# A change to a kernel

A Trainium2 kernel in raw Bass. Each change is traced through the code before it is run; then its result is given, and at the end why.

## The inputs

The reference program's inputs, by name, type and shape:

~~~text
x: float32 [6250, 256]
src: int32 [106250]
dst: int32 [106250]
edge_type_8: int32 [106250]
L0_gnn_w0: float32 [256, 256]
L0_gnn_w1: float32 [256, 256]
L1_gnn_W: float32 [8, 256, 256]
L1_gnn_attn_src: float32 [8, 32]
L1_gnn_attn_dst: float32 [8, 32]
~~~

## The kernel

This version passes the check below. Parts that the changes do not touch are left out, as marked.

~~~python
from contextlib import ExitStack
import concourse.bass as bass
from concourse import mybir
P = 128
F32 = mybir.dt.float32
BF16 = mybir.dt.bfloat16
I32 = mybir.dt.int32
I16 = mybir.dt.int16
ALU = mybir.AluOpType
ACT = mybir.ActivationFunctionType
X = mybir.AxisListType.X
BIG = 1.0e30
# ... lines 13 to 15 left out
SLOPE = 0.2
def graph_layers(nc, x, xT, src, dst, etype, w0, w1, W, WT, attn_src, attn_dst, out):
    N, D = x.shape
    E = src.shape[0]
    R = W.shape[0]
    H, HD = attn_src.shape
    DC = D // P
    NT = -(-N // P) + 1
    NP_ = NT * P
    ET = -(-E // P)
    TAIL = E - (ET - 1) * P
    B = P // H
    NB = -(-(ET + NT - 2) // B)
    STEPS = B * NB
    BLK = -(-STEPS // P)
    KP = BLK * P
# ... lines 32 to 34 left out
    AW = D + H
    NACC = 4
    KW = 2 * P + 2
    SLOTS = B + 1
    assert D == H * HD and B * H == P
    def dram(name, shape, dt):
        return nc.dram_tensor(name, shape, dt, kind="Internal").ap()
    edge_rows_d = dram("edge_rows_d", [KP, 4 * P], F32)
    step_rows_d = dram("step_rows_d", [KP, P], I16)
    step_tile_d = dram("step_tile_d", [KP], I32)
    sums_d = [dram(f"sums_d{u}", [NP_, D], F32) for u in range(NACC)]
    ha_d = dram("ha_d", [NP_, R * AW], F32)
    x1_d = dram("x1_d", [NP_, D], F32)
    kl_d = dram("kl_d", [KP * H, KW], F32)
# ... lines 49 to 54 stand in the diff
        def sem(name):
            return ctx.enter_context(nc.semaphore(name))
        HALF = DC * NP_
        nodes = sb("nodes", [P, NT * AW], F32)
        region = sb("region", [P, 2 * HALF], F32)
        ZW = 4864 + NT * RH
        edge_z = sb("edge_z", [P, ZW], F32)
        type_t = sb("type_t", [P, KP], F32)
        local_t = sb("local_t", [P, KP], F32)
        idx_t = sb("idx_t", [P, KP], I32)
        ident = sb("ident", [P, P], F32)
        iota_row = sb("iota_row", [P, P], F32)
        before = sb("before", [P, P], BF16)
        nfeat = sb("nfeat", [P, P], BF16)
        pick = sb("pick", [P, H * SLOTS], F32)
# ... lines 70 to 73 left out
        idx_slot = sb("idx_slot", [P, 2, B], I32)
        ps = ctx.enter_context(nc.psum_tensor("ps", [P, 8, 512], F32))
        assert D * NT <= HALF
        def view(base, at, *shape):
            n = 1
            for s in shape:
                n *= s
            v = base[:, at:at + n]
            names = "abcd"[:len(shape)]
            if len(shape) > 1:
                v = v.rearrange(f"p ({' '.join(names)}) -> p {' '.join(names)}",
                                **{k: s for k, s in zip(names, shape)})
            return v
        o = 0
        rows_i = view(nodes, o, 3, BLK, P).bitcast(I32); o += 3 * BLK * P
        rows_f = view(nodes, o, BLK, 4 * P); o += BLK * 4 * P
        step_f = view(nodes, o, BLK, 4 * P); o += BLK * 4 * P
        firsts = view(nodes, o, KP); o += KP
        cmp = view(nodes, o, KP); o += KP
        step_local = view(nodes, o, BLK, P); o += BLK * P
        assert o <= NT * D
        o = 0
        dm = view(nodes, o, BLK, P + 1); o += BLK * (P + 1)
        valid = view(nodes, o, BLK, P); o += BLK * P
        kl_rows = view(nodes, o, BLK, KW); o += BLK * KW
# ... lines 99 to 104 stand in the diff
        w_nat = view(region, HALF + NT * D - R * DC * D, R, DC, D)
        SPLIT = (NT - R * DC) // 2
        o = 2 * KP + 2 * DC * D
        step16 = view(edge_z, o, BLK * P // 2).bitcast(I16).rearrange("p (b e) -> p b e", b=BLK); o += BLK * P
        misc = view(edge_z, o, 512); o += 512
        xs0 = [view(edge_z, o + DC * P * h, DC, P) for h in range(2)]; o += 2 * DC * P
        assert o <= ZW
# ... lines 112 to 130 left out
        tile_row = sb("tile_row", [1, KP], I32)
        wab = sb("wab", [P, DC, 2 * RH], F32)
        xT_sb = view(region, 0, DC, NP_)
        y_sb = view(region, HALF, NT * D)
        o = 0
        src_t = view(edge_z, o, KP); o += KP
        trash_t = view(edge_z, o, KP); o += KP
        w0_sb = view(edge_z, o, DC, D); o += DC * D
        w1_sb = view(edge_z, o, DC, D); o += DC * D
        eq = [view(edge_z, o + 256 * h, 256).bitcast(BF16).rearrange("p (u e) -> p u e", u=4) for h in range(2)]; o += 512
        onehot = [view(edge_z, o + 256 * h, 256).bitcast(BF16).rearrange("p (u e) -> p u e", u=4) for h in range(2)]; o += 512
        counts = [view(edge_z, o + 512 * h, 4, P) for h in range(2)]; o += 1024
        xs = [view(edge_z, o + DC * P * h, DC, P) for h in range(2)]; o += 2 * DC * P
        sums = [sb("sums0", [P, 4, D], F32)]
        zeros = sums[0][:, :, :].rearrange("p u n -> p (u n)")[:, 0:NZ]
        sums.append(view(edge_z, o, 4, D)); o += 4 * D
        eqj = view(edge_z, o, 2 * P).bitcast(BF16).rearrange("p (u e) -> p u e", u=4); o += 2 * P
# ... lines 148 to 151 left out
        parts = [view(region, HALF + 2 * NACC * D * h, NACC, 2, D) for h in range(2)]
        o = HALF + 4 * NACC * D
        wT_sb = view(region, o, DC, R * D); o += DC * R * D
        h_out = [view(region, o + R * AW * h, R, AW) for h in range(2)]; o += 2 * R * AW
        assert o <= 2 * HALF
        xts = [view(edge_z, 2 * DC * P * h, 2, DC, P) for h in range(2)]
        o = 2 * KP
        assert 4 * DC * P + 2 * D <= o
        xn = [view(edge_z, 4 * DC * P, 2, D), view(edge_z, o + DC * D, 2, D)]; o += 2 * DC * D
        x2t = [view(edge_z, o + 2 * DC * P * h, DC, 2 * P) for h in range(2)]; o += 4 * DC * P
        tmp = [view(edge_z, o + 2 * D * h, 2, D) for h in range(2)]; o += 4 * D
        b_sb = view(edge_z, o, NT * RH); o += NT * RH
# ... lines 164 to 168 left out
        acc = view(nodes, 0, NT * AW)
        o = 0
        rows = [view(region, o + B * AW * s, B, AW) for s in range(4)]; o += 4 * B * AW
        sel = [view(region, o + 4 * P * q, 4, P) for q in range(4)]; o += 16 * P
        apart = [view(region, o + 4 * P * h, 4, P) for h in range(2)]; o += 8 * P
        feat = [view(region, o + B * P // 2 * h, B * P // 2).bitcast(BF16) for h in range(2)]; o += B * P
        st = [view(region, o + 4 * P * h, 4, P) for h in range(2)]; o += 8 * P
# ... lines 176 to 193 stand in the diff
        hm = view(edge_z, o, 1); o += 1
        inits = view(edge_z, o, 2); o += 2
        top = view(edge_z, o, H); o += H
        drop = view(edge_z, o, H); o += H
        factor = view(edge_z, o, H); o += H
        fm = view(edge_z, o, H); o += H
        assert o <= 4864
        o = 0
        den = view(region, o, 2, 2, H); o += 4 * H
        res = [view(region, o + 2 * D * h, 2, D) for h in range(2)]; o += 4 * D
        fin = [view(region, o + D * h, D) for h in range(2)]; o += 2 * D
        x1_back = [sums[0][:, 2 * h:2 * h + 2, :] for h in range(2)]
# ... lines 206 to 215 stand in the diff
            fin_made""".split()
# ... lines 217 to 226 stand in the diff
         fin_made) = [sem(n) for n in names]
        row_in = [sem(f"row_in{h}") for h in range(2)]
        x0_x = [sem(f"x0_x{h}") for h in range(2)]
        parts_in = [sem(f"parts_in{h}") for h in range(2)]
# ... lines 231 to 236 stand in the diff
        scattered = [[sem(f"scattered{h}{u}") for u in range(4)] for h in range(2)]
        gath = [[sem(f"gath{s}{q}") for q in range(4)] for s in range(4)]
        block = ctx.enter_context(nc.Block())
        ds = bass.ds
        NQ = STEPS // 4
        ITN = NT // 2
        ITS = NB
        assert NT % 2 == 0 and NT < ITS
        SU = {}
        def rows_left(eng, h, times):
            if isinstance(times, int) and times <= 0:
# ... lines 248 to 250 left out
        def read_tiles(eng, at, n):
            regs = [eng.alloc_register(f"tile{k}_{nc.next_id()}") for k in range(n)]
            eng.load(regs, tile_row[0:1, ds(at, n)])
            return [eng.snap(r, min_val=0, max_val=NT - 1) for r in regs]
        def in_pairs(eng, first, end, body):
            with eng.Fori(0, (end - first) // 2) as i:
# ... lines 257 to 260 left out
        def ring(s, turn, by):
            return (s + by) % 4, turn + (s + by) // 4
        def is_batch(b):
            return not isinstance(b, int) or 0 <= b < NB
        def in_batches(eng, body):
            for i in range(-1, NB + 1):
                body(i, i % 4, i // 4)
        @block.vector
        def _(v):
# ... lines 270 to 332 left out
            for b in range(BLK):
                v.wait_ge(tables_ps, b + 1)
                v.tensor_copy(local_t[:, b * P:b * P + P], ps[:, 2 + b % 2, 0:P]).then_inc(local_out, 1)
# ... lines 336 to 351 left out
            def match_sources(it):
                for q in range(4):
                    h, g, k = q % 2, 4 * it + q, 16 * it + 4 * q
                    v.wait_ge(counts_made, g + 1)
                    v.tensor_tensor(onehot[h], iota_row[:, :].unsqueeze(1).to_broadcast([P, 4, P]),
                                    local_t[:, ds(k, 4)].unsqueeze(2).to_broadcast([P, 4, P]), ALU.is_equal)
                    v.wait_ge(row_in[h], 16 * (2 * it + q // 2 + 1))
                    for u in range(4):
                        last = v.tensor_scalar(eq[h][:, u, :], row16[h][:, u, :], src_t[:, ds(k + u, 1)],
                                               None, ALU.is_equal)
                    last.then_inc(onehots, 1)
                    v.wait_ge(onehots, g + 1)
                    for u in range(4):
                        last = v.tensor_tensor_reduce(out=eqj[:, u, :], in0=eq[h][:, u, :], in1=before[:, :], scale=1.0,
                                                      scalar=0.0, op0=ALU.mult, op1=ALU.add,
                                                      accum_out=dup[:, 4 * h + u:4 * h + u + 1])
                    last.then_inc(eq_used, 1)
                    v.wait_ge(eq_used, g + 3)
                    v.scalar_tensor_tensor(out=dup2[:, 4 * h:4 * h + 4], in0=dup[:, 4 * h:4 * h + 4], scalar=1.0,
                                           in1=trash_t[:, ds(k, 4)], op0=ALU.min,
                                           op1=ALU.mult).then_inc(dup_scaled, 1)
                    v.wait_ge(dup_scaled, g + 1)
                    rows_left(v, h, 2 * it + q // 2 - 1)
                    v.tensor_tensor(idx_slot[:, 0, 4 * q:4 * q + 4], dup2[:, 4 * h:4 * h + 4],
                                    src_t[:, ds(k, 4)], ALU.add).then_inc(slots_ready, 1)
# ... lines 377 to 388 left out
            def square_digits():
# ... lines 390 to 399 left out
                do(v.scalar_tensor_tensor(out=c[:, 0:1], in0=ident[:, 1:2], scalar=-2.0, in1=c[:, 0:1],
                                          op0=ALU.mult, op1=ALU.add))
                do(v.tensor_tensor(c[:, 0:1], c[:, 0:1], ident[:, 4:5], ALU.add))
                do(v.tensor_scalar(c[:, 1:2], ident[:, 2:3], 4.0, None, ALU.mult))
                do(v.tensor_scalar(c[:, 2:3], ident[:, 3:4], -2.0 * P, None, ALU.mult))
                do(v.tensor_scalar(c[:, 3:4], ident[:, 4:5], -2.0, None, ALU.mult))
                do(v.tensor_scalar(nf, iota_row[:, :], c[:, 1:2], c[:, 0:1], ALU.mult, ALU.add))
                do(v.tensor_scalar(nd, ni, 7, None, ALU.logical_shift_right))
                do(v.tensor_copy(nh, nd))
                do(v.scalar_tensor_tensor(out=nf, in0=nh, scalar=c[:, 2:3], in1=nf, op0=ALU.mult, op1=ALU.add))
                do(v.tensor_scalar(nd, ni, P - 1, None, ALU.bitwise_and))
                do(v.tensor_copy(nh, nd))
                do(v.scalar_tensor_tensor(out=nfeat[:, :], in0=nh, scalar=c[:, 3:4], in1=nf, op0=ALU.mult, op1=ALU.add))
            def borders():
                v.wait_ge(lasts_io, 16 * 3)
                keep, lead = kl_rows[:, :, 0:P], kl_rows[:, :, P + 2:KW]
                do(v.tensor_tensor(keep, dm[:, :, 1:P + 1], dm[:, :, 0:P], ALU.is_equal))
                do(v.tensor_tensor(lead, dm[:, :, 1:P + 1], dm[:, :, 0:1].to_broadcast([P, BLK, P]), ALU.is_equal))
                do(v.tensor_tensor(keep, keep, valid, ALU.mult))
                SU["firsts_kept"] = n[0]
                do(v.tensor_tensor(lead, lead, valid, ALU.mult))
# ... lines 421 to 425 left out
                do(v.scalar_tensor_tensor(out=pj[:, 2:3], in0=pj[:, 0:1], scalar=float(SLOTS), in1=pj[:, 1:2],
                                          op0=ALU.mult, op1=ALU.add))
                for h in range(H):
                    last = v.tensor_scalar(pick[:, h * SLOTS:(h + 1) * SLOTS], iota_row[:, 0:SLOTS], float(h * SLOTS),
                                           pj[:, 2:3], ALU.add, ALU.is_equal)
                do(last)
            def whole_steps():
                v.wait_ge(firsts_io, 16 * 3)
# ... lines 434 to 439 stand in the diff
            square_digits()
            match_sources(2)
            borders()
# ... lines 443 to 449 stand in the diff
            for h in range(2):
                rows_left(v, h, 2 * ITS)
            v.sem_inc(parts_used, 2)
            v.sem_inc(x0_used, 2)
            v.sem_inc(xn_made, 4)
            for h in range(2):
                v.sem_inc(x1_kept[h], 16)
            def normalise(it, par, turns):
# ... lines 458 to 460 left out
                for h in range(2):
                    v.tensor_scalar(xn[par][:, h, :], tmp[par][:, h, :], moments[par][:, h, 0:1],
                                    rstd[par][:, h:h + 1], ALU.subtract, ALU.mult).then_inc(xn_made, 1)
            def node_sums(it, par, turns):
# ... lines 465 to 467 left out
                v.tensor_tensor(x1, sums_of[:, 0, :, :], sums_of[:, 1, :, :], ALU.add).then_inc(halves_made, 1)
                if not (isinstance(it, int) and it == 0):
# ... lines 470 to 472 left out
                v.tensor_tensor(x1, x1, sums_of[:, 2, :, :], ALU.add).then_inc(parts_used, 1)
                v.wait_ge(x0_ps, it + 3)
                v.wait_ge(parts_used, it + 3)
                v.tensor_tensor(x1, ps[:, par, :].rearrange("p (t n) -> p t n", t=2), x1, ALU.add).then_inc(x0_used, 1)
                v.wait_ge(x0_used, it + 3)
                v.scalar_tensor_tensor(out=x1, in0=x1, scalar=0.0,
                                       in1=nodes[:, ds(2 * it * D, 2 * D)].rearrange("p (t n) -> p t n", t=2),
                                       op0=ALU.max, op1=ALU.add).then_inc(relu_made, 1)
# ... lines 481 to 488 left out
                v.tensor_scalar(veps[par][:, :], moments[par][:, :, 1], LN_EPS, None, ALU.add).then_inc(veps_made, 1)
# ... lines 490 to 499 left out
            v.memset(lev, 0.0).then_inc(begun, 1)
            v.wait_ge(begun, 1)
            v.wait_ge(acc_zero, 1)
            v.sem_inc(b_made, 2)
            v.sem_inc(prod_made, 2)
# ... lines 505 to 508 left out
            def prepare(b, s, q):
                g = 4 * b + q
                if q == 0:
                    v.tensor_tensor(tmask[s % 2], type_t[:, ds(B * b, B)].unsqueeze(2).to_broadcast([P, B, R]),
                                    iota8[:, :].unsqueeze(1).to_broadcast([P, B, R]), ALU.is_equal).then_inc(mask_made, 1)
                    v.wait_ge(mask_made, b + 1)
                v.wait_ge(b_made, g + 3)
                v.tensor_tensor(prod[q % 2], ps[:, 5 + q % 2, 0:4 * RH]
                                .rearrange("p (u h r) -> p u h r", u=4, h=H),
                                tmask[s % 2][:, 4 * q:4 * q + 4, :].unsqueeze(2).to_broadcast([P, 4, H, R]),
                                ALU.mult).then_inc(prod_made, 1)
                v.wait_ge(prod_made, g + 3)
                v.tensor_reduce(bsel[s % 2][:, 4 * q:4 * q + 4, :], prod[q % 2], X, ALU.add).then_inc(bsel_made, 1)
            def weigh(b, s, q):
                if q == 0:
                    v.wait_ge(w_ready, b + 1)
                v.tensor_tensor(rows[s][:, 4 * q:4 * q + 4, 0:D].rearrange("p u (h d) -> p u h d", h=H),
                                rows[s][:, 4 * q:4 * q + 4, 0:D].rearrange("p u (h d) -> p u h d", h=H),
                                rows[s][:, 4 * q:4 * q + 4, D:AW].unsqueeze(3).to_broadcast([P, 4, H, HD]),
                                ALU.mult).then_inc(msgs, 1)
            def add_sums(b, q, tile):
                for u in range(4):
                    at = B * b + 4 * q + u
# ... lines 532 to 535 left out
                    v.tensor_tensor(acc[:, ds(tile[u] * AW, AW)], ps[:, u, 0:AW], acc[:, ds(tile[u] * AW, AW)],
                                    ALU.add).then_inc(added, 1)
            def rescale(b, tile):
                v.wait_ge(fm_ps, b + 1)
                v.wait_ge(added, B * b + 4)
                by = ps[:, 6, 4 * RH:4 * RH + H]
                sums_at = acc[:, ds(tile * AW, D)].rearrange("p (h d) -> p h d", h=H)
                den_at = acc[:, ds(tile * AW + D, H)]
                v.scalar_tensor_tensor(out=sums_at, in0=by.unsqueeze(2).to_broadcast([P, H, HD]), scalar=1.0,
                                       in1=sums_at, op0=ALU.add, op1=ALU.mult).then_inc(scaled, 1)
                v.scalar_tensor_tensor(out=den_at, in0=by, scalar=1.0, in1=den_at,
                                       op0=ALU.add, op1=ALU.mult).then_inc(scaled, 1)
            tile_regs = [v.alloc_register(f"sum_tile{k}") for k in range(B)]
            def batch(i, s, t):
# ... lines 550 to 553 left out
                if a:
                    if older:
                        v.load(tile_regs, tile_row[0:1, ds(B * i - B - 4, B)])
                        tile = [v.snap(r, min_val=0, max_val=NT - 1) for r in tile_regs]
                    else:
                        v.load(tile_regs[4:], tile_row[0:1, ds(B * i - B, B - 4)])
                        tile = [None] * 4 + [v.snap(r, min_val=0, max_val=NT - 1) for r in tile_regs[4:]]
                    weigh(i - 1, was, 0)
                    if older:
# ... lines 563 to 571 stand in the diff
                    v.wait_ge(sloped, i + 1)
                    turn = (4 * t + s) // 2 if isinstance(t, int) else 2 * t + s // 2
                    v.wait_ge(kl_in[h], 16 * (turn + 1))
                    v.tensor_tensor_scan(run, kl[h][:, 0:P], s_row[h], 0.0, ALU.mult, ALU.max).then_inc(run_made, 1)
                    v.tensor_tensor_reduce(out=led, in0=kl[h][:, P + 2:KW], in1=s_row[h], scale=1.0, scalar=0.0,
                                           op0=ALU.mult, op1=ALU.max, accum_out=hm).then_inc(hm_made, 1)
                if p:
                    prepare(i + 1, s + 1, 0)
                if a:
                    add_sums(i - 1, 0, tile[4:8])
# ... lines 582 to 590 stand in the diff
                if c:
                    v.wait_ge(swept, 2 * i + 2)
                    for n, ends in enumerate((fore.rearrange("p h k -> p (h k)"), back[:, 1:H * SLOTS + 1])):
# ... lines 594 to 600 stand in the diff
                    prepare(i + 1, s + 1, 1)
                if a:
                    add_sums(i - 1, 1, tile[8:12])
                if c:
                    v.wait_ge(picked_made, 2 * i + 2)
                    v.tensor_tensor_scan(peak, kl[h][:, 0:P], s_row[h], inits[:, 0:1], ALU.mult,
                                         ALU.max).then_inc(fore_made, 1)
                    v.wait_ge(drop_made, 2 * i + 1)
                    v.tensor_tensor(drop, carry, top, ALU.subtract).then_inc(drop_made, 1)
                    v.wait_ge(fore_made, i + 1)
                    v.tensor_tensor_scan(peak[:, ::-1], kl[h][:, 1:P + 1][:, ::-1], peak[:, ::-1], inits[:, 1:2],
                                         ALU.mult, ALU.max).then_inc(peaked, 1)
                if a:
                    weigh(i - 1, was, 3)
                if c:
                    v.wait_ge(peaked, i + 3)
                    v.tensor_tensor(s_row[h], s_row[h], peak, ALU.subtract).then_inc(shifted, 1)
                    v.wait_ge(drop_made, 2 * i + 2)
                    v.tensor_copy(carry, fore[:, :, B]).then_inc(carry_kept, 1)
# ... lines 620 to 625 left out
                if c:
                    v.wait_ge(factors, i + 1)
                    v.tensor_scalar(fm, factor, 1.0, ident[:, 0:1], ALU.subtract, ALU.mult).then_inc(fm_made, 1)
            in_batches(v, batch)
            add_sums(NB - 1, 3, read_tiles(v, STEPS - 4, 4))
# ... lines 631 to 634 left out
            def finish(it, par):
                v.wait_ge(frstd_made, it + 1)
                for h in range(2):
                    v.wait_ge(stored[h], 16 * (it + 1))
                    v.tensor_scalar(fin[h], res[par][:, h, :], moments[par][:, h, 0:1], rstd[par][:, h:h + 1],
                                    ALU.subtract, ALU.mult).then_inc(fin_made, 1)
            def residual_sums(it, par, turns):
                x2 = res[par]
                two = acc[:, ds(2 * it * AW, 2 * AW)].rearrange("p (t n) -> p t n", t=2)
                v.tensor_scalar(den[:, 0, :, :], two[:, :, D:AW], DEN_EPS, None, ALU.add).then_inc(den_made, 1)
# ... lines 645 to 648 left out
                v.tensor_tensor(x2.rearrange("p t (h d) -> p t h d", h=H),
                                two[:, :, 0:D].rearrange("p t (h d) -> p t h d", h=H),
                                den[:, 1, :, :].unsqueeze(3).to_broadcast([P, 2, H, HD]), ALU.mult).then_inc(res_made, 1)
# ... lines 652 to 655 left out
                v.tensor_tensor(x2, x2, x1_back[par], ALU.add).then_inc(sum_made, 1)
# ... lines 657 to 664 left out
                v.tensor_scalar(veps[par][:, :], moments[par][:, :, 1], LN_EPS, None, ALU.add).then_inc(fveps_made, 1)
# ... lines 666 to 669 left out
        def _(sp):
# ... lines 671 to 681 left out
            for a, att in enumerate((attn_src, attn_dst)):
                sp.dma_start(acol[:, a, :], att.rearrange("h d -> (h d)").rearrange("(c p) -> p c", p=P),
                             allow_slow_non_contiguous=True).then_inc(weights_in, 16)
            sp.dma_start(w_nat, W.rearrange("r (c p) f -> p r c f", p=P)).then_inc(weights_in, 16)
            sp.wait_ge(setup, SU["rows"])
            sp.dma_start(edge_rows_d.rearrange("(b p) n -> p b n", p=P), rows_f).then_inc(rows_stored, 16)
            sp.wait_ge(pads_set, 4)
            def zero_sums(u):
                sp.dma_start(sums_d[u].rearrange("(p n) w -> p (n w)", p=P).rearrange("p (a n) -> p a n", n=NZ),
                             zeros.unsqueeze(1).to_broadcast([P, HALF // NZ, NZ])).then_inc(zeroed, 16)
            zero_sums(0)
            sp.wait_ge(setup, SU["tiles"])
            sp.dma_start(step_tile_d.rearrange("(b p) -> p b", p=P), j_i[:, 0:BLK],
                         allow_slow_non_contiguous=True).then_inc(steps_stored, 16)
# ... lines 696 to 704 left out
            def source_rows(it):
                for q in range(4):
                    sp.wait_ge(eq_used, 4 * it + q + 1)
                    sp.dma_start(row16[q % 2][:, :, :],
                                 step_rows_d[ds(16 * it + 4 * q, 4), :].partition_broadcast(P)).then_inc(row_in[q % 2], 16)
            source_rows(0)
            sp.wait_ge(setup, SU["end"])
            sp.wait_ge(tables_out, BLK)
            source_rows(1)
            sp.wait_ge(setup, SU["lasts"])
            sp.dma_start(last_d[0:1].rearrange("(a n) -> a n", a=1), dm[0:1, 0, 0:1]).then_inc(lasts_io, 16)
            sp.dma_start(last_d[1:1 + KP].rearrange("(b p) -> p b", p=P), dm[:, :, P],
                         allow_slow_non_contiguous=True).then_inc(lasts_io, 16)
            sp.wait_ge(lasts_io, 32)
            sp.dma_start(dm[:, :, 0], last_d[0:KP].rearrange("(b p) -> p b", p=P),
                         allow_slow_non_contiguous=True).then_inc(lasts_io, 16)
            source_rows(2)
            sp.wait_ge(setup, SU["feats"])
            for a in range(3):
                sp.dma_start(feat_d[a, :].rearrange("(b p e) -> p b e", p=P, e=P), feats[a]).then_inc(feat_kept, 16)
            source_rows(3)
            sp.wait_ge(setup, SU["firsts_kept"])
            sp.dma_start(first_d[KP:KP + 1].rearrange("(a n) -> a n", a=1), dm[0:1, 0, 0:1]).then_inc(firsts_io, 16)
            sp.dma_start(first_d[0:KP].rearrange("(b p) -> p b", p=P), kl_rows[:, :, 0],
                         allow_slow_non_contiguous=True).then_inc(firsts_io, 16)
            sp.wait_ge(firsts_io, 32)
            sp.dma_start(kl_rows[:, :, P], first_d[1:KP + 1].rearrange("(b p) -> p b", p=P),
                         allow_slow_non_contiguous=True).then_inc(firsts_io, 16)
            source_rows(4)
            source_rows(5)
# ... lines 735 to 750 stand in the diff
            for h in range(2):
                rows_left(sp, h, 2 * ITS)
            def load_nodes(it, par, turns):
                sp.wait_ge(parts_used, it + 1)
                for u in range(NACC):
                    sp.dma_start(parts[par][:, u, :, :], sums_d[u][ds(2 * it * P, 2 * P), :]
                                 .rearrange("(t p) n -> p t n", p=P)).then_inc(parts_in[par], 16)
                sp.wait_ge(x0_ps, it + 1)
                sp.dma_start(x2t[par], xT_sb[:, :, ds(2 * it * P, 2 * P)]).then_inc(x0_x[par], 16)
            def keep_nodes(it, par):
                sp.wait_ge(xn_made, 2 * it + 6)
                sp.dma_start(x1_d[ds(2 * it * P, 2 * P), :].rearrange("(t p) n -> p t n", p=P),
# ... lines 763 to 767 left out
            load_nodes(1, 1, 0)
            in_pairs(sp, 2, ITN, node_pair)
            keep_nodes(ITN - 2, (ITN - 2) % 2)
            keep_nodes(ITN - 1, (ITN - 1) % 2)
            sp.wait_ge(begun, 1)
            def load_steps(b, par):
                sp.wait_ge(st_ps, 4 * b + 4)
# ... lines 775 to 780 stand in the diff
                sp.dma_start(x1_back[par], x1_d[ds(2 * it * P, 2 * P), :]
                             .rearrange("(t p) n -> p t n", p=P)).then_inc(x1_in[par], 16)
            def store_out(it):
                for h in range(2):
                    sp.wait_ge(fin_made, 2 * it + h + 5)
                    sp.dma_start(out[ds((2 * it + h) * P, P), :], fin[h]).then_inc(stored[h], 16)
            load_x1(0, 0)
# ... lines 788 to 798 left out
        def _(g):
# ... lines 800 to 803 left out
            for b in range(BLK):
                g.indirect_dma_start(step_f[:, b, :], None, edge_rows_d,
                                     bass.IndirectOffsetOnAxis(ap=i_i[:, b:b + 1], axis=0),
                                     bounds_check=KP - 1, oob_is_err=True).then_inc(step_rows, 16)
            node_bound = g.snap(g.to_reg(NP_ - 1))
            row_bound = g.snap(g.to_reg(NP_ * R - 1))
            def scatter(it):
                for q in range(4):
# ... lines 812 to 814 left out
                    for u in range(4):
# ... lines 816 to 818 left out
                        g.indirect_dma_start(sums_d[u],
                                             bass.IndirectOffsetOnAxis(ap=idx_slot[:, 0, 4 * q + u:4 * q + u + 1], axis=0),
                                             sums[h][:, u, :], None, bounds_check=node_bound, oob_is_err=True,
                                             compute_op=ALU.add).then_inc(scattered[h][u], 16)
# ... lines 823 to 826 left out
            def add_parts(it, par, turns):
                two = parts[par][:, 2:4, :, :]
                g.wait_ge(parts_in[par], 16 * NACC * (turns + 1))
                g.tensor_tensor(two[:, 0, :, :], two[:, 0, :, :], two[:, 1, :, :], ALU.add).then_inc(pooled, 1)
# ... lines 831 to 842 left out
            def gather(b, s):
                g.wait_ge(idx_ready, b + 1)
                for q in range(4):
                    g.wait_ge(segs, B * b + 4 * q + 4)
                    g.sem_inc(pool_turns, 1)
                    for u in range(4):
                        k = 4 * q + u
                        g.indirect_dma_start(rows[s][:, k, :], None, ha_rows,
                                             bass.IndirectOffsetOnAxis(ap=idx_slot[:, s % 2, k:k + 1], axis=0),
                                             bounds_check=row_bound, oob_is_err=True).then_inc(gath[s][q], 16)
            g.wait_ge(begun, 1)
# ... lines 854 to 863 left out
        def _(a):
# ... lines 865 to 867 left out
            def copy_x(it):
                for h in range(2):
                    a.wait_ge(y_ps, 2 * it + h + 1)
                    a.copy(xs0[h], xT_sb[:, :, ds((2 * it + h) * P, P)]).then_inc(y_x, 1)
            def copy_y(it):
                for h in range(2):
                    a.wait_ge(y_ps, 2 * it + h + 3)
                    a.copy(y_sb[:, ds((2 * it + h) * D, D)], ps[:, h, 0:D]).then_inc(y_done, 1)
# ... lines 876 to 884 left out
            for b in range(BLK):
# ... lines 886 to 889 left out
                a.copy(src_t[:, cols], ps[:, b % 2, 0:P]).then_inc(tables_out, 1)
            a.sem_inc(counts_copied, 2)
            a.sem_inc(sums_copied, 2)
            def copy_sums(it, q):
# ... lines 894 to 896 left out
                a.copy(sums[h][:, :, :],
                       ps[:, 2 + 2 * h:4 + 2 * h, :].rearrange("p b (u n) -> p (b u) n", u=2)).then_inc(sums_copied, 1)
            def evacuate(it):
                for q in range(4):
                    a.wait_ge(counts_made, 4 * it + q + 3)
                    a.wait_ge(sums_made, 4 * it + q + 1)
                    a.copy(counts[q % 2], ps[:, q % 2, :].rearrange("p (u e) -> p u e", u=4)).then_inc(counts_copied, 1)
# ... lines 904 to 917 left out
            def copy_nodes(it, par):
                a.wait_ge(xt_ps, it + 3)
                a.copy(xts[par], ps[:, 2, :].rearrange("p (h c n) -> p h c n", h=2, c=DC)).then_inc(xts_made, 1)
            def copy_tables(it):
                for h in range(2):
                    tile = 2 * it + h
                    a.wait_ge(h_stored[h], 16 * (it + 1))
                    for q in range(4):
                        a.wait_ge(h_made, 4 * tile + q + 1)
                        a.copy(h_out[h][:, 2 * q:2 * q + 2, 0:D],
                               ps[:, 4 + q, :].rearrange("p (r n) -> p r n", r=2)).then_inc(h_copied, 1)
                    a.wait_ge(ab_ps, tile + 1)
                    a.copy(b_sb[:, ds(tile * RH, RH)], ps[:, 3, RH:2 * RH])
                    a.copy(h_out[h][:, :, D:AW],
                           ps[:, 3, 0:RH].rearrange("p (r n) -> p r n", r=R)).then_inc(ab_copied, 1)
                    a.wait_ge(h_copied, 4 * tile + 8)
                    a.wait_ge(ab_copied, tile + 2)
                    a.dma_start(ha_d[ds(tile * P, P), :], h_out[h].rearrange("p r w -> p (r w)")).then_inc(h_stored[h], 16)
# ... lines 936 to 943 left out
            def indices(b, par):
                a.copy(idx_slot[:, par, :], idx_t[:, ds(B * b, B)]).then_inc(idx_ready, 1)
            indices(0, 0)
            indices(1, 1)
            a.wait_ge(begun, 1)
            a.sem_inc(st_made, 1)
            def node_rows(b, q):
                g = 4 * b + q
                a.wait_ge(st_ps, g + 9)
                a.wait_ge(b_made, g + 1)
                a.activation(st[q % 2].rearrange("p u e -> p (u e)"), ps[:, 4, :], ACT.Relu).then_inc(st_made, 1)
            def distances(b, q):
                for u in range(4):
                    last = a.activation(apart[q % 2][:, u, :], iota_row[:, :], ACT.Abs,
                                        bias=local_t[:, ds(B * b + 4 * q + u, 1)], scale=-1.0)
                last.then_inc(aparts, 1)
            def one_hots(b, q):
                a.wait_ge(aparts, 4 * b + q + 1)
                a.wait_ge(segs, B * b + 4 * q + 52)
                a.activation(sel[q].rearrange("p u e -> p (u e)"), apart[q % 2].rearrange("p u e -> p (u e)"), ACT.Relu,
                             bias=ones[:, 0:1], scale=-1.0).then_inc(sel_made, 1)
            def batch(i, s, t):
# ... lines 966 to 974 stand in the diff
                    distances(i - 1, 1)
                if p:
# ... lines 977 to 985 stand in the diff
                    node_rows(i + 1, 1)
                if w:
# ... lines 988 to 996 stand in the diff
                    node_rows(i + 1, 2)
                if w:
                    one_hots(i - 1, 3)
                if c:
                    a.wait_ge(drop_made, 2 * i + 2)
                    a.activation(factor, drop, ACT.Exp).then_inc(factors, 1)
                if p:
                    node_rows(i + 1, 3)
                if c:
                    distances(i, 0)
                    a.wait_ge(shifted, i + 1)
                    a.activation(e_row, s_row[h], ACT.Exp).then_inc(exps, 1)
                    one_hots(i, 0)
                    a.wait_ge(w_turned, i + 1)
                    a.copy(rows[s][:, :, D:AW], ps[:, 7, 0:P].rearrange("p (k h) -> p k h", k=B)).then_inc(w_ready, 1)
            in_batches(a, batch)
        @block.tensor
        def _(t):
            t.wait_ge(setup, SU["firsts"])
            for b in range(BLK):
                mm = t.matmul(ps[:, 4 + b // 4, (b % 4) * P:(b % 4) * P + P], lhsT=cf[:, b:b + 1].to_broadcast([P, P]),
                              rhs=ident[:, :], start=True, stop=True)
# ... lines 1019 to 1021 left out
            def y_products(it):
                for h in range(2):
                    t.wait_ge(y_x, 2 * it + h + 1)
                    t.wait_ge(y_done, 2 * it + h + 1)
                    for c in range(DC):
                        mm = t.matmul(ps[:, h, 0:D], lhsT=xs0[h][:, c, :], rhs=w1_sb[:, c, :],
                                      start=(c == 0), stop=(c == DC - 1))
                    mm.then_inc(y_ps, 1)
            with t.Fori(0, SPLIT) as it:
# ... lines 1031 to 1127 left out
            t.wait_ge(begun, 1)
            t.sem_inc(st_ps, 8)
            t.sem_inc(segs, 64)
            tile_regs = [t.alloc_register(f"score_tile{k}") for k in range(B)]
            def node_rows(b, s, t4, q):
                g = 4 * b + q
                if q == 0:
                    turn = b // 2 if isinstance(b, int) else 2 * t4 + s // 2
                    t.wait_ge(feat_in[s % 2], 16 * (turn + 1))
                t.wait_ge(st_made, g + 1)
                t.matmul(ps[:, 4, :], lhsT=nfeat[:, :], rhs=feat[s % 2][:, 4 * P * q:4 * P * q + 4 * P],
                         start=True, stop=True).then_inc(st_ps, 1)
            def destination_scores(b, q, tile):
                g = 4 * b + q
                t.wait_ge(st_made, g + 2)
                t.wait_ge(prod_made, g + 1)
                if q == 1 and is_batch(b - 2):
                    t.wait_ge(scaled, 2 * b - 2)
                for u in range(4):
                    mm = t.matmul(ps[:, 5 + q % 2, RH * u:RH * u + RH], lhsT=st[q % 2][:, u, :],
                                  rhs=b_sb[:, ds(tile[4 * q + u] * RH, RH)], start=True, stop=True)
                mm.then_inc(b_made, 1)
            def sum_edges(b, s, q):
                t.wait_ge(msgs, 4 * b + q + 1)
                t.wait_ge(sel_made, 4 * b + q + 1)
                for u in range(4):
                    t.wait_ge(added, B * b + 4 * q + u + 1)
                    t.matmul(ps[:, u, 0:AW], lhsT=sel[q][:, u, :], rhs=rows[s][:, 4 * q + u, :],
                             start=True, stop=True).then_inc(segs, 1)
            def batch(i, s, t4):
# ... lines 1158 to 1161 left out
                if p:
                    t.load(tile_regs, tile_row[0:1, ds(B * i + B, B)])
                    tile = [t.snap(r, min_val=0, max_val=NT - 1) for r in tile_regs]
                    node_rows(i + 1, nxt, t4n, 0)
                if w:
                    t.wait_ge(fm_made, i)
                    t.wait_ge(sel_made, 4 * i - 3)
                    t.matmul(ps[:, 6, 4 * RH:4 * RH + H], lhsT=sel[0][:, 0, :], rhs=fm, start=True,
# ... lines 1170 to 1190 stand in the diff
                for q in range(1, 4):
                    if w:
                        sum_edges(i - 1, was, q)
                    if p:
                        destination_scores(i + 1, q, tile)
                        if q < 3:
                            node_rows(i + 1, nxt, t4n, q + 1)
                if c:
                    t.wait_ge(exps, i + 1)
                    t.transpose(ps[:, 7, 0:P], e_row, ident[:, :]).then_inc(w_turned, 1)
# ... lines 1201 to 1222 left out
~~~

## The check

Each version is built for the chip and then run in the instruction-level simulator with its race detector on. The run must end, and the outputs must be finite and agree with the reference within bounds. A version can fail by a data race, a semaphore race, a deadlock, NaN or inf, wrong values, a read of memory that it has not written, or a refusal by the build. The simulator fills memory that was never written with NaN and refuses most reads of bytes that still belong to an earlier tile. The race detector takes semaphore waits and drains, with what follows from them, as order. Queue order serves between TensorE's matmuls and transposes, except in the row-tile case below; on another engine it does not order a compute instruction's write after an earlier compute instruction's read, whatever the distance. It also counts as data races, when nothing orders them, two engines on one PSUM bank and 32-partition quadrant, reads included; two matmuls from different row tiles of one tiling mode into one bank and quadrant; and two Pool instructions in which different Q7 cores both read or both write the same 16 partitions, the cores being counted from each operand's start partition. A wait on an engine's compute instruction covers its earlier compute instructions. Most reads of SBUF or PSUM bytes last written under another tensor's name are refused, padding included.

## Change 1, to the kernel above

~~~diff
--- before.py
+++ after.py
@@ -49,6 +49,8 @@
     feat_d = dram("feat_d", [3, KP * P], BF16)
     last_d = dram("last_d", [1 + KP], F32)
     first_d = dram("first_d", [KP + 1], F32)
+    whole_d = dram("whole_d", [2, KP], F32)
+    level_d = dram("level_d", [KP // B, 2 * H * SLOTS], F32)
     with ExitStack() as ctx:
         def sb(name, shape, dt):
             return ctx.enter_context(nc.sbuf_tensor(name, shape, dt))
@@ -99,6 +101,8 @@
         feats = [view(nodes, o + BLK * P // 2 * a, BLK * P // 2).bitcast(BF16)
                  .rearrange("p (b e) -> p b e", b=BLK) for a in range(3)]; o += 3 * BLK * P // 2
         near = view(nodes, o, BLK, P); o += BLK * P
+        links_c = view(nodes, 0, 2, B)
+        links_x = view(nodes, 2 * B, 2, H, SLOTS)
         assert o <= BLK * 7 * P
         square = view(nodes, BLK * 11 * P, BLK, P).bitcast(I32)
         digit = view(nodes, BLK * 12 * P, BLK, P).bitcast(I32)
@@ -176,18 +180,18 @@
         prod = [view(region, o + 4 * RH * h, 4, H, R) for h in range(2)]; o += 8 * RH
         bsel = [view(region, o + P * h, B, H) for h in range(2)]; o += 2 * P
         tmask = [view(region, o + B * R * h, B, R) for h in range(2)]; o += 2 * B * R
-        a_c = [view(region, o + P * h, B, H) for h in range(2)]; o += 2 * P
+        z_c = [view(region, o + P * h, B, H) for h in range(2)]; o += 2 * P
         assert o <= 2 * HALF
         o = 0
         kl = [view(edge_z, o + KW * h, KW) for h in range(2)]; o += 2 * KW
         s_row = [view(edge_z, o + P * h, P) for h in range(2)]; o += 2 * P
-        z_row = [view(edge_z, o + P * h, P) for h in range(2)]; o += 2 * P
         run = view(edge_z, o, P); o += P
         peak = view(edge_z, o, P); o += P
         led = view(edge_z, o, P); o += P
         e_row = view(edge_z, o, P); o += P
-        lev = view(edge_z, o, 4, H, SLOTS); o += 4 * H * SLOTS
-        lev_W, lev_A, lev_K, lev_H = [view(edge_z, o - (4 - n) * H * SLOTS, H * SLOTS) for n in range(4)]
+        lev = view(edge_z, o, 2, H, SLOTS); o += 2 * H * SLOTS
+        lev_A, lev_H = [view(edge_z, o - (2 - n) * H * SLOTS, H * SLOTS) for n in range(2)]
+        links = [view(edge_z, o + 2 * H * SLOTS * h, 2, H * SLOTS) for h in range(2)]; o += 4 * H * SLOTS
         fore = view(edge_z, o, H, SLOTS); o += H * SLOTS
         back = view(edge_z, o, H * SLOTS + 1); o += H * SLOTS + 1
         picked = [view(edge_z, o + H * SLOTS * n, H * SLOTS) for n in range(2)]; o += 2 * H * SLOTS
@@ -206,10 +210,10 @@
         names = """pads_set edges_in weights_in wx_in iotas setup rows_stored firsts_made step_rows steps_stored
             tables_ps tables_out local_out wab_ps x_in xT_in nodes_padded y_x y_ps y_done zeroed
             onehots eq_used dup_scaled slots_ready counts_made counts_copied sums_made sums_copied
-            step_tables lasts_io feat_kept firsts_io kl_kept
+            step_tables lasts_io feat_kept firsts_io kl_kept links_io links_made
             halves_made pooled parts_used x0_ps x0_used relu_made stats_made stats_seen aggr_made veps_made rstd_made
             xn_made xt_ps xts_made ab_ps ab_copied tabs_in h_made h_copied
-            begun idx_ready mask_made st_ps st_made b_made prod_made bsel_made ac_made turned z_out sloped
+            begun idx_ready mask_made st_ps st_made b_made prod_made bsel_made z_made zl_made turned sloped
             run_made hm_made lev_ps lev_in swept picked_made fore_made drop_made carry_kept peaked shifted
             factors fm_made fm_ps scaled exps w_turned w_ready aparts sel_made acc_zero pool_turns msgs segs added
             den_made rden_made res_made sum_made fstats_made fstats_seen faggr_made fveps_made frstd_made
@@ -217,10 +221,10 @@
         (pads_set, edges_in, weights_in, wx_in, iotas, setup, rows_stored, firsts_made, step_rows, steps_stored,
          tables_ps, tables_out, local_out, wab_ps, x_in, xT_in, nodes_padded, y_x, y_ps, y_done, zeroed,
          onehots, eq_used, dup_scaled, slots_ready, counts_made, counts_copied, sums_made, sums_copied,
-         step_tables, lasts_io, feat_kept, firsts_io, kl_kept,
+         step_tables, lasts_io, feat_kept, firsts_io, kl_kept, links_io, links_made,
          halves_made, pooled, parts_used, x0_ps, x0_used, relu_made, stats_made, stats_seen, aggr_made, veps_made, rstd_made,
          xn_made, xt_ps, xts_made, ab_ps, ab_copied, tabs_in, h_made, h_copied,
-         begun, idx_ready, mask_made, st_ps, st_made, b_made, prod_made, bsel_made, ac_made, turned, z_out, sloped,
+         begun, idx_ready, mask_made, st_ps, st_made, b_made, prod_made, bsel_made, z_made, zl_made, turned, sloped,
          run_made, hm_made, lev_ps, lev_in, swept, picked_made, fore_made, drop_made, carry_kept, peaked, shifted,
          factors, fm_made, fm_ps, scaled, exps, w_turned, w_ready, aparts, sel_made, acc_zero, pool_turns, msgs, segs, added,
          den_made, rden_made, res_made, sum_made, fstats_made, fstats_seen, faggr_made, fveps_made, frstd_made,
@@ -231,6 +235,7 @@
         x1_kept = [sem(f"x1_kept{h}") for h in range(2)]
         feat_in = [sem(f"feat_in{h}") for h in range(2)]
         kl_in = [sem(f"kl_in{h}") for h in range(2)]
+        links_in = [sem(f"links_in{h}") for h in range(2)]
         x1_in = [sem(f"x1_in{h}") for h in range(2)]
         stored = [sem(f"stored{h}") for h in range(2)]
         h_stored = [sem(f"h_stored{h}") for h in range(2)]
@@ -434,6 +439,15 @@
                 do(v.tensor_tensor(kl_rows[:, :, P + 1], kl_rows[:, :, KW - 1], kl_rows[:, :, P], ALU.mult))
                 SU["kl"] = n[0]
                 v.memset(nodes[:, N // P * D:NT * D], 0.0).then_inc(nodes_padded, 1)
+            def link_rows():
+                NBX = KP // B
+                v.wait_ge(links_io, 16 * 4)
+                v.memset(links_x, 0.0).then_inc(links_made, 1)
+                v.wait_ge(links_made, 1)
+                v.tensor_copy(links_x[0:NBX, 0, :, 1:SLOTS],
+                              links_c[0:NBX, 0, :].unsqueeze(1).to_broadcast([NBX, H, B])).then_inc(links_made, 1)
+                v.tensor_copy(links_x[0:NBX, 1, :, 0:B],
+                              links_c[0:NBX, 1, :].unsqueeze(1).to_broadcast([NBX, H, B])).then_inc(links_made, 1)
             match_sources(0)
             edge_features()
             match_sources(1)
@@ -443,7 +457,11 @@
             match_sources(3)
             match_sources(4)
             whole_steps()
-            with v.Fori(5, ITS) as it:
+            match_sources(5)
+            match_sources(6)
+            match_sources(7)
+            link_rows()
+            with v.Fori(8, ITS) as it:
                 match_sources(it)
             v.wait_ge(sums_copied, NQ + 2)
             v.wait_ge(x_in, 32)
@@ -563,9 +581,12 @@
                         add_sums(i - 2, 3, tile[0:4])
                     rescale(i - 1, tile[4])
                 if c:
-                    v.wait_ge(z_out, i + 1)
-                    v.scalar_tensor_tensor(out=s_row[h], in0=z_row[h], scalar=SLOPE, in1=z_row[h],
-                                           op0=ALU.mult, op1=ALU.max).then_inc(sloped, 1)
+                    for q in range(4):
+                        v.wait_ge(gath[s][q], 64 * (t + 1))
+                    v.tensor_tensor(z_c[h], rows[s][:, :, D:AW], bsel[h], ALU.add).then_inc(z_made, 1)
+                    v.wait_ge(z_made, i + 1)
+                    v.scalar_tensor_tensor(out=z_c[h], in0=z_c[h], scalar=SLOPE, in1=z_c[h],
+                                           op0=ALU.mult, op1=ALU.max).then_inc(zl_made, 1)
                 if a:
                     weigh(i - 1, was, 1)
                 if c:
@@ -582,9 +603,10 @@
                 if c:
                     v.wait_ge(lev_in, i + 1)
                     v.wait_ge(carry_kept, i + 1)
-                    v.tensor_tensor_scan(fore.rearrange("p h k -> p (h k)"), lev_W, lev_A, 0.0,
+                    v.wait_ge(links_in[h], 16 * (turn + 1))
+                    v.tensor_tensor_scan(fore.rearrange("p h k -> p (h k)"), links[h][:, 0, :], lev_A, 0.0,
                                          ALU.mult, ALU.max).then_inc(swept, 1)
-                    v.tensor_tensor_scan(back[:, 0:H * SLOTS][:, ::-1], lev_K[:, ::-1], lev_H[:, ::-1], 0.0,
+                    v.tensor_tensor_scan(back[:, 0:H * SLOTS][:, ::-1], links[h][:, 1, :][:, ::-1], lev_H[:, ::-1], 0.0,
                                          ALU.mult, ALU.max).then_inc(swept, 1)
                 if a:
                     weigh(i - 1, was, 2)
@@ -594,7 +616,7 @@
                         v.tensor_tensor_reduce(out=picked[n], in0=ends, in1=pick[:, :], scale=1.0, scalar=0.0,
                                                op0=ALU.mult, op1=ALU.add,
                                                accum_out=inits[:, n:n + 1]).then_inc(picked_made, 1)
-                    carry = lev[:, 1, :, 0]
+                    carry = lev[:, 0, :, 0]
                     v.tensor_tensor(top, carry, back[:, 0:H * SLOTS].rearrange("p (h k) -> p h k", h=H)[:, :, 0],
                                     ALU.max).then_inc(drop_made, 1)
                 if p:
@@ -735,16 +757,28 @@
             sp.wait_ge(setup, SU["kl"])
             for h in range(H):
                 sp.dma_start(kl_d.rearrange("(b p h) n -> p b h n", p=P, h=H)[:, :, h, :], kl_rows).then_inc(kl_kept, 16)
+            for n, col in enumerate((KW - 1, P + 1)):
+                sp.dma_start(whole_d[n, :].rearrange("(b p) -> p b", p=P), kl_rows[:, :, col],
+                             allow_slow_non_contiguous=True).then_inc(links_io, 16)
             source_rows(6)
             source_rows(7)
             sp.wait_ge(kl_kept, 16 * H)
             sp.wait_ge(feat_kept, 16 * 3)
+            sp.wait_ge(links_io, 32)
+            for n in range(2):
+                sp.dma_start(links_c[0:KP // B, n, :], whole_d[n, :].rearrange("(b k) -> b k", k=B)).then_inc(links_io, 16)
+            source_rows(8)
+            sp.wait_ge(links_made, 3)
+            sp.dma_start(level_d.rearrange("b n -> b n"),
+                         links_x[0:KP // B, :, :, :].rearrange("p a h k -> p (a h k)")).then_inc(links_io, 16)
+            source_rows(9)
+            sp.wait_ge(links_io, 16 * 5)
             sp.wait_ge(nodes_padded, 1)
             NF = N // P
             sp.dma_start(nodes[:, 0:NF * D].rearrange("p (t w) -> p t w", w=D),
                          x[0:NF * P, :].rearrange("(t p) w -> p t w", p=P)).then_inc(x_in, 16)
             sp.dma_start(nodes[0:N - NF * P, NF * D:(NF + 1) * D], x[NF * P:N, :]).then_inc(x_in, 16)
-            with sp.Fori(8, ITS) as it:
+            with sp.Fori(10, ITS) as it:
                 source_rows(it)
             sp.wait_ge(sums_copied, NQ + 2)
             sp.dma_start(wT_sb, WT.rearrange("(c p) n -> p c n", p=P)).then_inc(tabs_in, 16)
@@ -775,6 +809,8 @@
                 sp.dma_start(feat[par][0:3, :], feat_d[:, ds(B * P * b, B * P)]).then_inc(feat_in[par], 16)
                 sp.wait_ge(peaked, b + 1)
                 sp.dma_start(kl[par], kl_d[ds(P * b, P), :]).then_inc(kl_in[par], 16)
+                sp.dma_start(links[par].rearrange("p a n -> p (a n)"),
+                             level_d[ds(b, 1), :].rearrange("a n -> (a n)").partition_broadcast(P)).then_inc(links_in[par], 16)
             in_pairs(sp, 0, NB, lambda b, par, turns: load_steps(b, par))
             def load_x1(it, par):
                 sp.wait_ge(sum_made, it + 1)
@@ -966,9 +1002,8 @@
                 h = s % 2
                 p, w, c = is_batch(i + 1), is_batch(i - 1), is_batch(i)
                 if c:
-                    for q in range(4):
-                        a.wait_ge(gath[s][q], 64 * (t + 1))
-                    a.copy(a_c[h], rows[s][:, :, D:AW]).then_inc(ac_made, 1)
+                    a.wait_ge(turned, i + 1)
+                    a.copy(s_row[h], ps[:, 7, 0:P]).then_inc(sloped, 1)
                     if not isinstance(i, int) or i + 2 < NB:
                         indices(i + 2, h)
                 if w:
@@ -977,9 +1012,6 @@
                     node_rows(i + 1, 0)
                 if w:
                     one_hots(i - 1, 1)
-                if c:
-                    a.wait_ge(turned, i + 1)
-                    a.copy(z_row[h], ps[:, 7, 0:P]).then_inc(z_out, 1)
                 if w:
                     distances(i - 1, 2)
                 if p:
@@ -988,9 +1020,9 @@
                     one_hots(i - 1, 2)
                 if c:
                     a.wait_ge(lev_ps, i + 1)
-                    both = ps[:, 7, :].rearrange("p (a k h) -> p a h k", a=4, h=H)
-                    a.copy(lev[:, 0:2, :, 1:SLOTS], both[:, 0:2, :, :])
-                    a.copy(lev[:, 2:4, :, 0:B], both[:, 2:4, :, :]).then_inc(lev_in, 1)
+                    both = ps[:, 7, 0:2 * P].rearrange("p (a k h) -> p a h k", a=2, h=H)
+                    a.copy(lev[:, 0, :, 1:SLOTS], both[:, 0, :, :])
+                    a.copy(lev[:, 1, :, 0:B], both[:, 1, :, :]).then_inc(lev_in, 1)
                 if w:
                     distances(i - 1, 3)
                 if p:
@@ -1170,21 +1202,17 @@
                              stop=True).then_inc(fm_ps, 1)
                     sum_edges(i - 1, was, 0)
                 if c:
-                    t.wait_ge(bsel_made, 4 * i + 4)
-                    t.wait_ge(ac_made, i + 1)
+                    t.wait_ge(zl_made, i + 1)
                     if w:
                         t.wait_ge(w_ready, i)
-                    t.matmul(ps[:, 7, 0:P], lhsT=bsel[h].rearrange("p k h -> p (k h)"), rhs=ident[:, :],
-                             start=True, stop=False)
-                    t.matmul(ps[:, 7, 0:P], lhsT=a_c[h].rearrange("p k h -> p (k h)"), rhs=ident[:, :],
-                             start=False, stop=True).then_inc(turned, 1)
+                    t.transpose(ps[:, 7, 0:P], z_c[h].rearrange("p k h -> p (k h)"), ident[:, :]).then_inc(turned, 1)
                 if p:
                     destination_scores(i + 1, 0, tile)
                     node_rows(i + 1, nxt, t4n, 1)
                 if c:
                     t.wait_ge(run_made, i + 1)
                     t.wait_ge(hm_made, i + 1)
-                    for n, col in enumerate((kl[h][:, KW - 1:KW], run[:, P - 1:P], kl[h][:, P + 1:P + 2], hm)):
+                    for n, col in enumerate((run[:, P - 1:P], hm)):
                         mm = t.matmul(ps[:, 7, n * P:n * P + P], lhsT=col.to_broadcast([P, P]), rhs=ident[:, :],
                                       start=True, stop=True)
                     mm.then_inc(lev_ps, 1)
~~~

### Trace

1. Hunks in order.
 - DRAM `whole_d`, `level_d`.
 - Views `links_c`, `links_x` at the start of `nodes`.
 - `a_c` becomes `z_c`; `z_row` goes; `lev` shrinks from 4 planes to 2; `links[2]` is added in `edge_z`.
 - Semaphores `links_io`, `links_made`, `z_made`, `zl_made`, `links_in[2]` come; `ac_made`, `z_out` go.
 - Vector: `link_rows()`, with `match_sources(5..7)` unrolled.
 - Vector batch: gather waits, add with `bsel[h]`, and the slope are now done before the transpose.
 - Scans read `links[h]`; `carry` is `lev[:, 0, :, 0]`.
 - SP: four small link DMAs, the `level_d` store, `source_rows(8)` and `(9)` unrolled, a `links` load per batch.
 - ACT: copies `s_row` from bank 7, and two `lev` planes.
 - PE: one transpose in place of two matmuls, two level matmuls in place of four; the `bsel_made` wait goes.

2. Sizes. The printed shapes suggest D=256, DC=2, H=8, R=8, B=16, SLOTS=17, KW=258. `edge_z` in the batch phase: kl 516, s_row 256, four rows 512, lev 272, links 544, fore 136, back 137, picked 272, small ones 35. The total is 2680, and `assert o <= 4864` holds. `KP // B` is 8*BLK partitions; `4 * DC * P + 2 * D <= o` asks KP >= 768, so BLK >= 6 and 48 or more partitions.

3. Do `links_c` (0..32) and `links_x` (32..304) in `nodes` destroy live data? They lie in `dm`, which is at least 774 words. SP's reads of `dm` are closed by `sp.wait_ge(lasts_io, 32)` and `sp.wait_ge(firsts_io, 32)`, and Vector's uses precede `SU["kl"]`. The later x load overwrites them after `sp.wait_ge(links_io, 16 * 5)`, and the whole_d reads of `kl_rows` finish by `links_io` 32. Closed on the printed lines.

4. Can SP and Vector block each other? `v.wait_ge(eq_used, g + 3)` implies a preset of 2. After `match_sources(7)` `eq_used` is 34. `source_rows(8)` passes q=0 (33) and q=1 (34) and stops at 35. Vector sits in `link_rows` at `links_io` 64; all four DMAs were issued before `source_rows(8)`, so it goes on. `links_made` reaches 3, and the loop from 8 feeds SP. `source_rows(5)` stops at 23 until `whole_steps` ends, whose `firsts_io` DMAs came earlier. No cycle.

5. Are the link values the old ones? `kl_d` row is step*H+h, so partition k*H+h of the old column matmul gave W[k] at (k,h), copied to slot 1+k. Now `whole_d[0, 16b+k]` goes to `links_x[b, 0, h, 1+k]`, and column P+1 to slots 0:B of plane 1. The memset supplies the remaining slots with zero, as the old memset of `lev` did. The two copies wait on `links_made` 1. Carry sits at slot 0 of `lev_A`, now plane 0. Values agree.

6. `links[h]` reuse: load b waits `peaked >= b+1`, with preset 2, so batch b-2 has passed its peak scan and the earlier scans. The reader waits `links_in[h]` at 16*(turn+1), with `turn` set earlier in the same batch. The source has completed by `links_io` 80. Ordered.

7. The first `memset(lev)` now covers 1284..1556, which meets `xn[0]` at 1024..1536. The waits before it are in lines left out (490 to 499), so nothing rests on this.

8. The new Vector add has two inputs:
`v.tensor_tensor(z_c[h], rows[s][:, :, D:AW], bsel[h], ALU.add).then_inc(z_made, 1)`.
`rows[s]` is covered by `gath[s][q]` at 64*(t+1), four DMAs of 16 each. Who covers `bsel[h]`? It is written by `v.tensor_reduce(bsel[s % 2]...).then_inc(bsel_made, 1)` in `prepare`, one batch earlier. The old reader was PE, behind `t.wait_ge(bsel_made, 4 * i + 4)`. That wait is removed, and no printed Vector line waits on `bsel_made`.

9. Middle trip, i=5: could another wait carry it? `rescale(4)` does `v.wait_ge(fm_ps, 5)`. PE raises that after `t.wait_ge(fm_made, 5)`, and `fm_made` 5 comes from the last Vector instruction of batch 4. `prepare(5, ., 0)` and `(5, ., 1)` stand before that; 2 and 3 belong to lines 620 to 625, which also precede the `fm` block. A wait on a compute instruction covers its engine's earlier compute ones, so `bsel` is ordered for every i >= 1.

10. First trip, i=0. In batch -1 `c` and `a` are false, so Vector runs only `prepare(0, ., q)`; no `fm` follows. In batch 0 `a` is false: no `weigh`, no `rescale`. The next Vector action is four `gath[0][q] >= 64` waits. Those DMAs depend on Pool's `idx_ready` and `segs`: ACT's index copy and PE's preset of 64. Neither follows Vector's `prepare(0, ., 3)`. ACT's and PE's work of batch -1 does not wait on `bsel_made` either. The last wait inside `prepare` is `prod_made`, before the reduce. So the reduce writing `bsel[0][:, 12:16, :]` and the add reading it have only the Vector queue between them. Lines 550 to 553 are unseen, but stand where the batch names `h`, `was`, `a`, `c`, `p`, `older` are set.

11. Does the queue suffice? The Trainium skill, "VectorE: DVE Perf Modes", says that the pipeline drain does not make a same-engine read after write safe, and reports stale reads of a just-written tile's tail. The check takes waits and explicit drains as order, and there is none here.

12. The rest of the batch. `z_c[h]` is reused two batches later, behind `sloped` of the batch between, which follows `turned`. The in-place slope waits on `z_made` i+1. PE's transpose waits on `zl_made` and `w_ready`. ACT's `s_row` copy finishes before `run_made`, so bank 7 is free for the level matmuls. ACT overwrites the score columns of `rows[s]` after `w_turned`, downstream of the add. All ordered.

13. Weighing: the link path closes in values, order and progress. The one open place is batch 0, where `bsel[0]` is read after the PE wait on `bsel_made` was dropped and no Vector wait replaced it. It holds on every schedule, since no chain of increments exists. The forecast is a data race on `bsel` between `prepare(0, ., 3)` and the first `z_c` add.

Verdict before the run: it fails with a data race (chance of passing: 12 in 100).

### Result

The version failed with a data race.

~~~text
RaceCondition: Single-core race (core 0)
READ(region) without proper synchronization with prior op WRITE(region) which is DVE instruction #3723, but this READ is only synchronized with DVE instructions through #3722.
Prior Instruction I-1346 : DVE TensorReduce wait:S[prod_made]>=6 out=[dt.float32@region_set+23648:[[25600, 128], [1, 32]]] in=[dt.float32@region_set+23296:[[25600, 128], [8, 32], [1, 8]]] op=AluOpType.add axis=AxisListType.X  update:S[bsel_made]++1
Current Instruction I-1351 : DVE TensorTensor wait:S[gath03]>=64 out=[dt.float32@region_set+24064:[[25600, 128], [1, 128]]] in=[dt.float32@region_set+256:[[25600, 128], [264, 16], [1, 8]], dt.float32@region_set+23552:[[25600, 128], [1, 128]]] op=AluOpType.add  update:S[z_made]++1
~~~

## Trying a fix

Steps 8 and 10 found this fault. Instruction #3723, I-1346, is the last reduce of `prepare(0, s, 3)`; its output at +23648 is words 96 to 127 of `bsel[0]`, which starts at +23552. I-1351 is batch 0's `z_c` add. A wait on `bsel_made` at `4 * i + 4`, before that add, supplies the order.

~~~diff
--- before.py
+++ after.py
@@ -584,4 +584,5 @@
                     for q in range(4):
                         v.wait_ge(gath[s][q], 64 * (t + 1))
+                    v.wait_ge(bsel_made, 4 * i + 4)
                     v.tensor_tensor(z_c[h], rows[s][:, :, D:AW], bsel[h], ALU.add).then_inc(z_made, 1)
                     v.wait_ge(z_made, i + 1)
~~~

Each batch raises `bsel_made` four times through `prepare`, so `4 * i + 4` counts exactly the reduces up to batch i, all issued before the add; the wait cannot block. It closes the read of `bsel[h]`. The remaining risk is a second fault hidden behind batch 0: the reuse of `z_c`, `links` or bank 7, or wrong link values. The trace found those ordered, though some neighbouring lines are left out. Chance of passing: 77 in 100.

The patched version passed the check.

The pass confirms that the missing wait was the fault and that the link path and reordered scores hold under the check; it was not run on a chip. The patch cures the fault and keeps the change. The forecast's "four times through `prepare`" leans on left-out lines 620 to 625, where `q` 2 and 3 likely stand. From batch 1 on, the wait repeats order that step 9 found. No second place shows in the printed lines.

## Why change 1 failed

The deciding rule, that queue order alone does not order a Vector read after a Vector write, comes from the check and the message. Before the change the reader was PE, protected by its own wait on `bsel_made`.

The VectorE page of the Trainium skill measured a stale tail only without a semaphore or an intervening op. Here `gath` waits stand between, which do not wait for the reduce, so harm on a chip is unclear and not run.

The trace in hindsight. The trace's forecast was right. Steps 8 and 10 decided it and hold: they ask who covers `bsel[h]` now and run i=0. The message confirms the pair, q=3, and `prod_made` as the last wait.

Step 9 leans on left-out lines for `prepare` 2 and 3, and on the unseen definition of `a`. Step 10 assumes that nothing in lines 550 to 553 waits; the message settles this. Step 3's claim on Vector's uses of `dm` and step 7's memset rest on unseen lines too. The patched version's pass supports the link path and that memset under the check.

To carry over. When a change moves the reader of a buffer onto the engine that writes it, TensorE aside, and removes the old reader's wait, look before the new read for an explicit drain, or for a wait on the writer's semaphore or on one whose count is reached only after the write. Run the first trip by hand, where waits that later trips inherit are absent.
